# A change to a kernel

A Trainium2 kernel in raw Bass. Each change is traced through the code before it is run; then its result is given, and at the end why.

## The inputs

The reference program's inputs, by name, type and shape:

~~~text
x: float32 [32, 64, 128]
ctx_512: float32 [32, 64, 64]
itok_BxS2xS_0_7: int32 [32, 64, 64]
L0_attn_W_dkv: float32 [128, 32]
L0_attn_W_uk: float32 [32, 512]
L0_attn_W_uv: float32 [32, 512]
L0_attn_W_dq: float32 [128, 64]
L0_attn_W_uq: float32 [64, 512]
L0_attn_W_qr: float32 [64, 256]
L0_attn_W_kr: float32 [128, 32]
L0_attn_W_out: float32 [512, 128]
L0_attn_idx_wq: float32 [128, 256]
L0_attn_idx_wk: float32 [128, 64]
L0_attn_idx_w: float32 [4]
L0_attn_raw_delta: float32 [16]
L0_xattn_proj_in: float32 [8, 256, 128]
L0_xattn_proj_out: float32 [8, 128, 256]
L0_ffn_router_w: float32 [8, 128]
L0_ffn_router_b: float32 [8]
L0_ffn_w1: float32 [8, 1024, 128]
L0_ffn_b1: float32 [8, 1024]
L0_ffn_w2: float32 [8, 128, 512]
L0_ffn_b2: float32 [8, 128]
L1_attn_in_proj_w: float32 [512, 128]
L1_attn_conv_w: float32 [256, 4]
L1_attn_conv_b: float32 [256]
L1_attn_x_proj_w: float32 [40, 256]
L1_attn_dt_proj_w: float32 [256, 8]
L1_attn_dt_proj_b: float32 [256]
L1_attn_A_log: float32 [256, 16]
L1_attn_D: float32 [256]
L1_attn_conv_wb: float32 [256, 4]
L1_attn_conv_bb: float32 [256]
L1_attn_x_proj_wb: float32 [40, 256]
L1_attn_dt_proj_wb: float32 [256, 8]
L1_attn_dt_proj_bb: float32 [256]
L1_attn_A_b_log: float32 [256, 16]
L1_attn_D_b: float32 [256]
L1_attn_out_proj_w: float32 [128, 256]
L1_xattn_ln1_g: float32 [128]
L1_xattn_ln1_b: float32 [128]
L1_xattn_ln2_g: float32 [128]
L1_xattn_ln2_b: float32 [128]
L1_xattn_a1_wq: float32 [16, 128, 32]
L1_xattn_a1_wk: float32 [16, 128, 32]
L1_xattn_a1_wv: float32 [16, 128, 32]
L1_xattn_a1_li1_w: float32 [512, 128]
L1_xattn_a1_li1_b: float32 [128]
L1_xattn_a1_lnx_g: float32 [128]
L1_xattn_a1_lnx_b: float32 [128]
L1_xattn_a1_lny_g: float32 [128]
L1_xattn_a1_lny_b: float32 [128]
L1_xattn_a1_ln3_g: float32 [128]
L1_xattn_a1_ln3_b: float32 [128]
L1_xattn_a1_li2_w: float32 [128, 512]
L1_xattn_a1_li2_b: float32 [512]
L1_xattn_a1_li3_w: float32 [512, 128]
L1_xattn_a1_li3_b: float32 [128]
L1_xattn_a2_wq: float32 [16, 128, 32]
L1_xattn_a2_wk: float32 [16, 64, 32]
L1_xattn_a2_wv: float32 [16, 64, 32]
L1_xattn_a2_li1_w: float32 [512, 128]
L1_xattn_a2_li1_b: float32 [128]
L1_xattn_a2_lnx_g: float32 [128]
L1_xattn_a2_lnx_b: float32 [128]
L1_xattn_a2_lny_g: float32 [64]
L1_xattn_a2_lny_b: float32 [64]
L1_xattn_a2_ln3_g: float32 [128]
L1_xattn_a2_ln3_b: float32 [128]
L1_xattn_a2_li2_w: float32 [128, 512]
L1_xattn_a2_li2_b: float32 [512]
L1_xattn_a2_li3_w: float32 [512, 128]
L1_xattn_a2_li3_b: float32 [128]
L1_ffn_g_info: float32 [12, 2, 128]
L1_ffn_W_qkv: float32 [128, 384]
L1_ffn_W_proj: float32 [128, 128]
L1_ffn_b_proj: float32 [128]
~~~

## The kernel

This version passes the check below. Parts that the changes do not touch are left out, as marked.

~~~python
from contextlib import ExitStack, contextmanager
import numpy as np
import concourse.bass as bass
from concourse import mybir
F32 = mybir.dt.float32
BF16 = mybir.dt.bfloat16
I32 = mybir.dt.int32
ALU = mybir.AluOpType
ACT = mybir.ActivationFunctionType
AX = mybir.AxisListType.X
P = 128
SEQ = 64
NSEQ = 32
# ... lines 14 to 19 stand in the diff
BIG = float(2.0 ** 100)
EXPERTS = 8
STATE = 16
REG = 5
def rope_tables():
    half = 16
    theta = (np.float32(1.0) / np.float32(10000.0) ** (np.float32(2.0) * np.arange(half, dtype=np.float32) / np.float32(32.0)))
# ... lines 27 to 111 left out
        out[m + "li1"] = tiles(x(m + "li1_w"))
        out[m + "li2"] = x(m + "li2_w")
        out[m + "li3"] = tiles(x(m + "li3_w"))
# ... lines 115 to 122 left out
    proj = np.zeros((16, 32, P), np.float32)
# ... lines 124 to 128 left out
        "proj": tiles(proj.reshape(512, P)),
# ... lines 130 to 133 left out
def pack(parts):
# ... lines 135 to 140 left out
    for name, a in parts.items():
        rows, c, shape = where[name]
        whole[:rows, c:c + int(np.prod(shape))] = a.reshape(rows, -1)
    return whole, where
class Core:
    def __init__(self, nc, ctx):
        self.nc, self.ctx, self.sems, self.w = nc, ctx, [], {}
    def keep(self, name, shape, dt=F32):
        return self.ctx.enter_context(self.nc.sbuf_tensor(name, shape, dt))
    def sem(self, name):
        s = self.stage_ctx.enter_context(self.nc.semaphore(name))
        self.sems.append(s)
        return s
# ... lines 154 to 163 left out
class Count:
    def __init__(self, eng, sem):
        self.eng, self.sem, self.n = eng, sem, 0
    def __call__(self, ins):
        self.n += 1
        ins.then_inc(self.sem, 1)
        self.eng.wait_ge(self.sem, self.n)
def groups(ap, k=SEQ):
# ... lines 172 to 234 stand in the diff
    W = G * SEQ
    X = PAIR if regs is not None else 0
    NT = 2 if narrow else 4
    PARTS = 1 if narrow else 2
    NI = NPAIR * PARTS
    extra = lambda i: X and i % PARTS == 0
    scored, lowered, expd, maskd, normed, turned, turned_sb, mixed, mixed_sb, chain = (k.sem(f"{tag}_{s}") for s in (
        "scored", "lowered", "expd", "maskd", "normed", "turned", "turned_sb", "mixed", "mixed_sb", "chain"))
    with ExitStack() as ctx:
        sb = lambda n, s: ctx.enter_context(nc.sbuf_tensor(f"{tag}_{n}", s, F32))
# ... lines 245 to 250 left out
        block = ctx.enter_context(nc.Block())
# ... lines 252 to 255 left out
        def mix(p, b):
            bank = 4 + 2 * (p % 2) + b if narrow else 6 + b
            return k.ps[bank][:, 0:NT * SEQ].rearrange("p (t q) -> p t q", t=NT)
        @block.tensor
        def _(pe):
            def score(i):
                p, part = divmod(i, PARTS)
# ... lines 263 to 372 left out
        def _(pool):
            for i in range(NI if masked else 0):
                pool.wait_ge(expd, i + 1)
                if i >= 2:
                    pool.wait_ge(turned, i - 1)
                nc.gpsimd.tensor_tensor(groups(kept[:, i % 2, :]), groups(prob[:, i % 2, :]),
                                        w["later"].unsqueeze(1).to_broadcast([P, G, SEQ]), ALU.mult).then_inc(maskd, 1)
# ... lines 380 to 409 left out
        def _(sp):
            for name, _ in PACKS:
                sp.dma_start(k.packs[name][:, :], aps[name]).then_inc(loaded, 16)
            sp.wait_ge(loaded, 16 * len(PACKS))
    for name, _ in PACKS:
        for part, (rows, at, shape) in where[name].items():
# ... lines 416 to 422 left out
def setup(k):
# ... lines 424 to 431 left out
    k.w.update(wq0=wq, wvo0=wvo, rope=rope, decay=decay, guide=guide, foldb=foldb, maskrowb=maskrowb)
    s_pe, s_act, s_dve = k.sem("setup_pe"), k.sem("setup_act"), k.sem("setup_dve")
    with nc.sbuf_tensor("turn", [64, 8], F32) as turn, nc.sbuf_tensor("unit", [P, 4], F32) as unit, \
            nc.sbuf_tensor("ropet", [64, SEQ], F32) as ropet, nc.Block() as block:
# ... lines 436 to 479 left out
def attn0(k):
    nc, w, X = k.nc, k.w, k.X
    with ExitStack() as ctx:
        sb = lambda n, s: ctx.enter_context(nc.sbuf_tensor(f"a0_{n}", s, F32))
        lat, Q, K, V, O = sb("lat", [64, CH]), sb("q", [96, 4, BCH, 2, SEQ]), sb("k", [96, CH]), sb("v", [P, NPAIR, 32]), sb("o", [P, 2, CH])
        with nc.sbuf_tensor("a0_soft", [64, 2, CH], F32) as soft, nc.sbuf_tensor("a0_kr", [64, CH], F32) as kr:
# ... lines 486 to 490 left out
            with nc.Block() as block:
# ... lines 492 to 507 left out
                def _(act):
# ... lines 509 to 511 left out
                    for i in range(9):
                        dst = groups(K[64:96, :]) if i == 0 else Q[64:96, (i - 1) // 2, :, (i - 1) % 2, :]
# ... lines 514 to 516 left out
                        nc.scalar.activation(soft[:, i % 2, :], soft[:, i % 2, :], ACT.Ln, bias=1.0).then_inc(logd, 1)
# ... lines 518 to 522 left out
                def _(dve):
                    link = Count(dve, chain)
                    def bound(i):
                        dve.wait_ge(raw, i + 1)
                        nc.vector.tensor_scalar(soft[:, i % 2, :], bank(i)[0:64, :], 40.0, None, ALU.min).then_inc(bounded, 1)
                    bound(0)
                    for i in range(9):
                        if i + 1 < 9:
                            bound(i + 1)
                        dve.wait_ge(logd, i + 1)
                        link(nc.vector.tensor_tensor(soft[:, i % 2, :], bank(i)[0:64, :], soft[:, i % 2, :], ALU.max))
                        dst = groups(kr[:, :]) if i == 0 else Q[0:64, (i - 1) // 2, :, (i - 1) % 2, :]
                        ins = nc.vector.tensor_tensor(dst, groups(soft[:, i % 2, :]), table, ALU.mult)
# ... lines 536 to 548 stand in the diff
        "sent", "picked", "gated", "gates_sb", "hidden", "scaled"))
    NT = 2 * EXPERTS
    with ExitStack() as ctx:
        sb = lambda n, s, dt=F32: ctx.enter_context(nc.sbuf_tensor(f"moe_{n}", s, dt))
# ... lines 553 to 558 stand in the diff
        def _(sp):
            sp.dma_start(weight[:, :], k.aps["gatew"][:, cols]).then_inc(sent, 16)
            sp.dma_start(pick[:, :], k.aps["pick"][:, cols]).then_inc(sent, 16)
        @block.tensor
        def _(pe):
            def hide(i):
                if i >= 4:
                    pe.wait_ge(scaled, i - 3)
                nc.tensor.matmul(k.ps[i % 4][:, :], w["pin"][:, i * P:(i + 1) * P], X[:, :], start=True, stop=True).then_inc(hidden, 1)
            hide(0)
            hide(1)
            for e in range(EXPERTS):
# ... lines 571 to 573 left out
                for s in range(2):
                    rows = slice(64 * s, 64 * s + 64)
                    ins = nc.tensor.matmul(k.ps[4 + 2 * (e % 2) + s][:, 0:256], w["ones"][rows], mine[rows, e, :],
                                           start=True, stop=True, tile_position=(64 * s, 0))
                ins.then_inc(gated, 1)
            pe.wait_ge(gates_sb, EXPERTS)
            for i in range(NT):
# ... lines 581 to 587 stand in the diff
                act.wait_ge(gated, e + 1)
                b = 4 + 2 * (e % 2)
                dst = gate[:, e, :].rearrange("p (n s q) -> p s n q", s=2, q=SEQ)
# ... lines 591 to 596 stand in the diff
            for e in range(EXPERTS):
                nc.vector.scalar_tensor_tensor(mine[:, e, :], pick[:, :], float(e), weight[:, :], ALU.is_equal,
                                               ALU.mult).then_inc(picked, 1)
            for i in range(NT):
                dve.wait_ge(hidden, i + 1)
# ... lines 602 to 608 stand in the diff
    with ExitStack() as ctx:
        sb = lambda n, s, dt=F32: ctx.enter_context(nc.sbuf_tensor(f"ffn_{n}", s, dt))
        L, hot, eq, hot2 = (sb(n, [P, T, EXPERTS]) for n in ("l", "hot", "eq", "hot2"))
        best, second, pr, ex = (sb(n, [P, T]) for n in ("best", "second", "pr", "ex"))
        G = sb("g", [P, EXPERTS, T])
        gate, S, H, O, acc = (sb("gate", [P, EXPERTS, CH]), sb("s", [P, 2, CH]), sb("h", [P, 2, 4, CH]), sb("o", [P, 2, CH]),
                              sb("acc", [P, CH]))
        logits, chain, raised, chosen, gated, gates_sb = (k.sem(f"ffn_{s}") for s in (
            "logits", "chain", "raised", "chosen", "gated", "gates_sb"))
        with nc.Block() as block:
# ... lines 619 to 632 left out
            def _(act):
                act.wait_ge(chain, 13)
                nc.scalar.activation(ex[:, :], ex[:, :], ACT.Exp).then_inc(raised, 1)
                for e in range(EXPERTS):
                    act.wait_ge(gated, e + 1)
                    nc.scalar.activation(gate[:, e, :], k.ps[1 + e % 2][:, :], ACT.Copy).then_inc(gates_sb, 1)
            @block.vector
            def _(dve):
# ... lines 641 to 653 left out
                link(nc.vector.scalar_tensor_tensor(L[:, :, :], hot[:, :, :], -BIG, L[:, :, :], ALU.mult, ALU.add))
# ... lines 655 to 657 left out
                link(nc.vector.tensor_scalar(best[:, :], ex[:, :], 1.0, None, ALU.add))
                link(nc.vector.reciprocal(best[:, :], best[:, :]))
                link(tt(ex[:, :], ex[:, :], best[:, :], ALU.mult))
                link(tt(hot[:, :, :], hot[:, :, :], full(best), ALU.mult))
                link(tt(hot2[:, :, :], hot2[:, :, :], full(ex), ALU.mult))
# ... lines 663 to 668 stand in the diff
                def give(e):
                    pe.wait_ge(hidden, 4 * e + 4)
                    if e >= 2:
                        pe.wait_ge(weighed, e - 1)
                    for f in range(4):
                        ins = nc.tensor.matmul(k.ps[4 + e % 2][:, :], w["w2"][:, e, f, :], H[:, e % 2, f, :], start=f == 0, stop=f == 3)
                    ins.then_inc(down, 1)
                for e in range(EXPERTS):
                    for f in range(4):
                        i = 4 * e + f
                        if i >= 2:
                            pe.wait_ge(hidden, i - 1)
                        for half in range(2):
                            at = e * 1024 + (4 * half + f) * P
                            ins = nc.tensor.matmul(k.ps[2 * half + i % 2][:, :], w["w1"][:, at:at + P], X[:, :], start=True, stop=True)
                        ins.then_inc(up, 1)
# ... lines 685 to 690 stand in the diff
                    e, f = divmod(i, 4)
                    act.wait_ge(up, i + 1)
                    if i >= 2:
# ... lines 694 to 699 stand in the diff
                    dve.wait_ge(down, e + 1)
                    if e >= 2:
                        dve.wait_ge(summed, e - 1)
                    nc.vector.scalar_tensor_tensor(O[:, e % 2, :], k.ps[4 + e % 2][:, :], w["b2"][:, e:e + 1], gate[:, e, :],
                                                   ALU.add, ALU.mult).then_inc(weighed, 1)
                for e in range(EXPERTS):
                    if e >= 2:
                        dve.wait_ge(down, e - 1)
                    for f in range(4):
                        i = 4 * e + f
                        dve.wait_ge(silud, i + 1)
                        nc.vector.scalar_tensor_tensor(H[:, e % 2, f, :], k.ps[2 + i % 2][:, :], w["b1"][:, e, 4 + f:5 + f],
                                                       S[:, i % 2, :], ALU.add, ALU.mult).then_inc(hidden, 1)
# ... lines 713 to 718 stand in the diff
                    pool.wait_ge(weighed, e + 1)
                    if e == 0:
                        nc.gpsimd.tensor_copy(acc[:, :], O[:, 0, :]).then_inc(summed, 1)
# ... lines 722 to 728 stand in the diff
        sb = lambda n, s, dt=F32: ctx.enter_context(nc.sbuf_tensor(f"mb_{n}", s, dt))
        U, ZS = sb("u", [P, 2, 2, CH]), sb("zs", [P, 2, 2, CH])
        back = lambda ap: groups(ap)[:, :, ::-1]
        turned, cleared, inx, inz, padded, convd, chain, actd = (k.sem(f"mb_{s}") for s in (
            "turned", "cleared", "inx", "inz", "padded", "convd", "chain", "actd"))
        with nc.sbuf_tensor("mb_xr", [P, CH], F32) as XR, nc.sbuf_tensor("mb_pad", [P, 4, BCH, SEQ + 3], F32) as pad, \
                nc.sbuf_tensor("mb_conv", [P, 2, CH], F32) as conv, nc.Block() as block:
            @block.tensor
            def _(pe):
                for i in range(4):
                    d, t = divmod(i, 2)
                    if i == 2:
                        pe.wait_ge(turned, 1)
                    src = XR if d else X
                    nc.tensor.matmul(k.ps[i][:, :], w["inT"][:, t * P:(t + 1) * P], src[:, :], start=True, stop=True).then_inc(inx, 1)
                    nc.tensor.matmul(k.ps[4 + i][:, :], w["inT"][:, (2 + t) * P:(3 + t) * P], src[:, :], start=True,
                                     stop=True).then_inc(inz, 1)
            @block.gpsimd
            def _(pool):
                nc.gpsimd.memset(pad[:, :, :, 0:3].rearrange("p i b l -> p (i b) l"), 0.0).then_inc(cleared, 1)
# ... lines 749 to 763 left out
            def _(dve):
# ... lines 765 to 767 left out
                for i in range(4):
# ... lines 769 to 772 left out
                    cw, dst = w[f"convw{d}"], groups(conv[:, i % 2, :])
# ... lines 774 to 779 left out
        DT, DU = sb("dt", [P, 2, 2, CH]), sb("du", [P, 2, 2, CH])
        BC = sb("bc", [96, 2, CH], BF16)
        xproj, cut, rates, rated, soft = (k.sem(f"mb_{s}") for s in ("xproj", "cut", "rates", "rated", "soft"))
        bchain, achain = k.sem("mb_bchain"), k.sem("mb_achain")
        with nc.sbuf_tensor("mb_low", [104, 2, CH], F32) as low, nc.sbuf_tensor("mb_mid", [96, 2, CH], BF16) as mid, nc.Block() as block:
# ... lines 785 to 831 left out
        with nc.sbuf_tensor("mb_da", [P, 2, 2 * CH], F32) as dA, nc.sbuf_tensor("mb_dbu", [P, 2, 2 * CH], F32) as dBu, \
                nc.sbuf_tensor("mb_st", [P, 2 * CH], F32) as st, nc.sbuf_tensor("mb_hc", [P, 2, 2 * CH], F32) as hC, \
                nc.sbuf_tensor("mb_br", [P, 2, CH], F32) as bR, nc.Block() as block:
# ... lines 835 to 848 left out
                def add(i):
                    d, n = divmod(i, STATE)
                    pe.wait_ge(read, i + 1)
                    for t in range(2):
                        ins = nc.tensor.matmul(k.ps[4 + 2 * d + t][:, :], w["ident"], hC[:, i % 2, t * CH:(t + 1) * CH],
                                               start=n == 0, stop=n == STATE - 1)
                    ins.then_inc(added, 1)
# ... lines 856 to 865 left out
            def _(act):
                for i in range(NI):
# ... lines 868 to 874 left out
                    for t in range(2):
                        ins = nc.scalar.activation(dA[:, i % 2, t * CH:(t + 1) * CH], DT[:, d, t, :], ACT.Exp,
                                                   scale=w["decay"][:, d, t, n:n + 1])
                    ins.then_inc(decayed, 1)
            @block.gpsimd
            def _(pool):
                for i in range(NI):
                    d, n = divmod(i, STATE)
                    pool.wait_ge(in_sb, i + 1)
                    if i >= 2:
                        pool.wait_ge(ran, i - 1)
                    nc.gpsimd.tensor_tensor(dBu[:, i % 2, :].rearrange("p (t c) -> p t c", t=2), DU[:, d],
                                            bR[:, i % 2, :].unsqueeze(1).to_broadcast([P, 2, CH]), ALU.mult).then_inc(fed_in, 1)
            @block.vector
            def _(dve):
                for i in range(NI):
# ... lines 891 to 894 left out
                    nc.vector.tensor_tensor_scan(st[:, :], dA[:, i % 2, :], dBu[:, i % 2, :], 0.0, ALU.mult, ALU.add).then_inc(ran, 1)
                    dve.wait_ge(ran, i + 1)
                    dve.wait_ge(outs_rep, i + 1)
                    if i >= 2:
                        dve.wait_ge(added, i - 1)
# ... lines 900 to 906 stand in the diff
                for i in range(4):
# ... lines 908 to 933 stand in the diff
    bank = lambda i, dst: k.ps[i % 8][:dst.shape[0], 0:dst.shape[1]]
    with nc.Block() as block:
        @block.tensor
        def _(pe):
            for i, (dst, terms) in enumerate(jobs):
                if i >= 8:
                    pe.wait_ge(by_dve if i % 2 else by_act, (i - 8) // 2 + 1)
                for n, (a, b) in enumerate(terms):
                    ins = nc.tensor.matmul(bank(i, dst), a, b, start=n == 0, stop=n == len(terms) - 1)
                ins.then_inc(done, 1)
        @block.scalar
        def _(act):
            for i in range(0, len(jobs), 2):
                act.wait_ge(done, i + 1)
                nc.scalar.activation(jobs[i][0], bank(i, jobs[i][0]), ACT.Copy).then_inc(by_act, 1)
        @block.vector
        def _(dve):
            for i in range(1, len(jobs), 2):
                dve.wait_ge(done, i + 1)
                nc.vector.tensor_copy(jobs[i][0], bank(i, jobs[i][0])).then_inc(by_dve, 1)
def mha(k, m, tag, x, xn, yn, yrows, masked, xo, parts, outs):
    nc, w = k.nc, k.w
    y = lambda t: t[0:yrows]
    with ExitStack() as ctx:
        sb = lambda n, s: ctx.enter_context(nc.sbuf_tensor(f"{tag}_{n}", s, F32))
        O = sb("o", [P, 4, CH])
        with nc.sbuf_tensor(f"{tag}_q", [P, 4, CH], F32) as Q, nc.sbuf_tensor(f"{tag}_k", [P, 4, CH], F32) as K, \
                nc.sbuf_tensor(f"{tag}_v", [P, NPAIR, 512], F32) as V:
            jobs = [(Q[:, t, :], [(w[m + "wq"][:, t * P:(t + 1) * P], xn[:, :])]) for t in range(4)]
            jobs += [(K[:, t, :], [(w[m + "wk"][:, t * P:(t + 1) * P], y(yn)[:, :])]) for t in range(4)]
# ... lines 964 to 1009 stand in the diff
    names = ("queried", "squared", "summed", "rooted", "aligned", "similar", "kept")
    queried, squared, summed, rooted, aligned, similar, kept = (k.sem(f"si_{s}") for s in names)
    cols = bass.ds(k.chunk * CH, CH)
    with nc.sbuf_tensor("si_sq", [P, CH], F32) as sq, nc.sbuf_tensor("si_r", [P, CH], F32) as root, nc.Block() as block:
        @block.tensor
        def _(pe):
            nc.tensor.matmul(k.ps[0][:, :], w["qnat"], X[:, :], start=True, stop=True).then_inc(queried, 1)
            pe.wait_ge(squared, 1)
            nc.tensor.matmul(k.ps[1][:, :], w["heads8"], sq[:, :], start=True, stop=True).then_inc(summed, 1)
            pe.wait_ge(aligned, 1)
            nc.tensor.matmul(k.ps[2][0:2, :], w["guide"][:, :], root[:, :], start=True, stop=True).then_inc(similar, 1)
        @block.scalar
        def _(act):
            act.wait_ge(queried, 1)
            nc.scalar.activation(sq[:, :], k.ps[0][:, :], ACT.Square).then_inc(squared, 1)
            act.wait_ge(summed, 1)
            nc.scalar.activation(root[:, :], k.ps[1][:, :], ACT.Ln).then_inc(rooted, 1)
            act.wait_ge(rooted, 1)
            nc.scalar.activation(root[:, :], root[:, :], ACT.Exp, scale=-0.5).then_inc(rooted, 1)
        @block.sync
        def _(sp):
            sp.dma_start(k.final[:, cols], X[:, :]).then_inc(kept, 16)
            sp.wait_ge(kept, 16)
        @block.vector
        def _(dve):
            dve.wait_ge(rooted, 2)
            nc.vector.tensor_tensor(root[:, :], root[:, :], k.ps[0][:, :], ALU.mult).then_inc(aligned, 1)
            dve.wait_ge(similar, 1)
            nc.vector.tensor_copy(k.sim[:, cols], k.ps[2][0:2, :])
def last(k):
# ... lines 1040 to 1042 left out
    with k.stage():
        chain, cleared = k.sem("cl_chain"), k.sem("cl_cleared")
        with nc.sbuf_tensor("cl_span", [2, 4], F32) as span, nc.Block() as block:
            @block.gpsimd
            def _(pool):
                nc.gpsimd.memset(Qx[:, :, :, :].rearrange("p t b c -> p (t b c)"), 0.0)
# ... lines 1049 to 1060 left out
    with nc.Fori(0, NCH) as chunk:
        with k.stage():
            cols = bass.ds(chunk * CH, CH)
            with ExitStack() as ctx:
                sb = lambda n, s: ctx.enter_context(nc.sbuf_tensor(f"la_{n}", s, F32))
                O, X, Z = sb("o", [P, 4, CH]), k.X, k.Z
                qm, km = (ctx.enter_context(nc.sbuf_tensor(f"la_{n}", [2, CH], BF16)) for n in ("qm", "km"))
                with nc.sbuf_tensor("la_q", [P, 4, CH], F32) as Q, nc.sbuf_tensor("la_k", [P, 4, CH], F32) as K, \
                        nc.sbuf_tensor("la_v", [P, NPAIR, 512], F32) as V:
# ... lines 1070 to 1072 left out
                        def _(sp):
                            sp.dma_start(X[:, :], k.final[:, cols]).then_inc(fetched, 16)
                            sp.wait_ge(fetched, 16)
                        @block.vector
                        def _(dve):
                            link = Count(dve, mchain)
                            ts = nc.vector.tensor_scalar
                            ts(qm[:, :], k.sim[:, cols], w["qa"], w["qc"], ALU.mult, ALU.add)
                            link(ts(km[:, :], k.sim[:, cols], w["ka"], w["kc"], ALU.mult, ALU.add))
                            nc.vector.memset(seqs(km)[:, :, 0:REG], 0.0)
                    wide = w["wide"]
                    tile = lambda n, t: wide[:, n, t * P:(t + 1) * P]
                    jobs = [(Q[:, t, :], [(tile(0, t), X[:, :]), (k.w["maskrowb"][:, :], qm[:, :])]) for t in range(4)]
                    jobs += [(K[:, t, :], [(tile(1, t), X[:, :]), (k.w["maskrowb"][:, :], km[:, :])]) for t in range(4)]
                    jobs += [(V[:, p, :], [(X[:, p * PAIR:(p + 1) * PAIR], wide[:, 2, :])]) for p in range(NPAIR)]
                    project(k, "la_in", jobs)
                    with nc.Block() as block:
                        @block.vector
                        def _(dve):
                            for j in range(4):
                                rows = slice(32 * j, 32 * j + 32)
                                src = Q[rows, :, :].rearrange("p t (b q) -> p t b q", q=SEQ)[:, :, :, 0:REG]
# ... lines 1095 to 1106 stand in the diff
                def _(sp):
                    sp.dma_start(k.aps["out"][:, cols], k.X[:, :]).then_inc(stored, 16)
                    sp.wait_ge(stored, 16)
STAGES = [attn0, moe, ffn, mamba, cross, similarity]
def build(nc, where, aps, upto=99):
    with ExitStack() as ctx:
        k = Core(nc, ctx)
        psum = ctx.enter_context(nc.psum_tensor("psum", [P, 8, 512], F32))
        k.ps_all = psum
        k.ps = [psum[:, i, :] for i in range(8)]
# ... lines 1117 to 1121 left out
        k.X, k.Z = k.keep("X", [P, CH]), k.keep("Z", [P, CH])
# ... lines 1123 to 1130 left out
                    def _(sp):
                        sp.dma_start(k.X[:, :], aps["xT"][:, bass.ds(chunk * CH, CH)]).then_inc(sent, 16)
                        sp.wait_ge(sent, 16)
                    @block.scalar
                    def _(act):
                        nc.scalar.preload_act_table_set("natural_log_exp_and_others")
# ... lines 1137 to 1144 left out
                        def _(sp):
                            sp.dma_start(aps["out"][:, bass.ds(chunk * CH, CH)], k.X[:, :]).then_inc(stored, 16)
                            sp.wait_ge(stored, 16)
# ... lines 1148 to 1154 left out
    for name, parts in PACKS:
# ... lines 1156 to 1158 left out
    for n, src in (("gatew", a["ctx_512"]), ("pick", a["itok_BxS2xS_0_7"])):
# ... lines 1160 to 1168 left out
~~~

## The check

Each version is built for the chip and then run in the instruction-level simulator with its race detector on. The run must end, and the outputs must be finite and agree with the reference within bounds. A version can fail by a data race, a semaphore race, a deadlock, NaN or inf, wrong values, a read of memory that it has not written, or a refusal by the build. The simulator fills memory that was never written with NaN and refuses most reads of bytes that still belong to an earlier tile.

## Change 1, to the kernel above

~~~diff
--- before.py
+++ after.py
@@ -14,6 +14,7 @@
 TOK = SEQ * NSEQ
 CH = 512
 NCH = TOK // CH
+HALF = CH // 2
 BCH = CH // SEQ
 PAIR = 2 * SEQ
 NPAIR = CH // PAIR
@@ -172,63 +173,67 @@
     return ap.rearrange("p (g k) -> p g k", k=k)
 def spread(ap, n):
     return ap.unsqueeze(2).to_broadcast([ap.shape[0], ap.shape[1], n])
-def layer_norm(k, tag, outs, src=None, total=None, rows=P, halves=2):
-    nc, w = k.nc, k.w
-    center, mean = (w["center"], w["mean"]) if rows == P else (w["center64"], w["mean64"])
-    n = CH // halves
-    summed, centered, squared, meaned, rooted, chain = (k.sem(f"{tag}_{s}") for s in (
-        "summed", "centered", "squared", "meaned", "rooted", "chain"))
-    with ExitStack() as ctx:
-        sq = ctx.enter_context(nc.sbuf_tensor(f"{tag}_sq", [rows, CH], F32))
-        rstd = ctx.enter_context(nc.sbuf_tensor(f"{tag}_rstd", [rows, CH], F32))
-        tmp = ctx.enter_context(nc.sbuf_tensor(f"{tag}_tmp", [rows, CH], F32))
-        z = total["z"] if total else src
-        block = ctx.enter_context(nc.Block())
-        cut = lambda t, h: t[0:rows, h * n:(h + 1) * n]
-        cps = lambda h: k.ps[h][0:rows, 0:n]
-        vps = lambda h: k.ps[2 + h][0:rows, 0:n]
-        @block.tensor
-        def _(pe):
-            for h in range(halves):
-                if total:
-                    pe.wait_ge(summed, h + 1)
-                nc.tensor.matmul(cps(h), center[0:rows], cut(z, h), start=True, stop=True).then_inc(centered, 1)
-            for h in range(halves):
-                pe.wait_ge(squared, h + 1)
-                nc.tensor.matmul(vps(h), mean[0:rows], cut(sq, h), start=True, stop=True).then_inc(meaned, 1)
-        @block.scalar
-        def _(act):
-            for h in range(halves):
-                act.wait_ge(centered, h + 1)
-                nc.scalar.activation(cut(sq, h), cps(h), ACT.Square).then_inc(squared, 1)
-            for h in range(halves):
-                act.wait_ge(meaned, h + 1)
-                nc.scalar.activation(cut(rstd, h), vps(h), ACT.Ln, bias=w["eps"][0:rows]).then_inc(rooted, 1)
-                act.wait_ge(rooted, 2 * h + 1)
-                nc.scalar.activation(cut(rstd, h), cut(rstd, h), ACT.Exp, scale=-0.5).then_inc(rooted, 1)
-        @block.vector
-        def _(dve):
-            link = Count(dve, chain)
-            for h in range(halves if total else 0):
-                parts = total["parts"]
-                for i, part in enumerate(parts):
-                    dst = cut(z, h)
-                    first = cut(total["psum"], h) if i == 0 else dst
-                    if i == 0 and total.get("bias") is not None:
-                        ins = nc.vector.scalar_tensor_tensor(dst, first, total["bias"], cut(part, h), ALU.add, ALU.add)
-                    else:
-                        ins = nc.vector.tensor_tensor(dst, first, cut(part, h), ALU.add)
-                    if i + 1 < len(parts):
-                        link(ins)
-                ins.then_inc(summed, 1)
-            for h in range(halves):
-                dve.wait_ge(rooted, 2 * h + 2)
-                for dst, gain, shift in outs:
-                    if gain is None:
-                        nc.vector.tensor_tensor(cut(dst, h), cps(h), cut(rstd, h), ALU.mult)
-                    else:
-                        link(nc.vector.scalar_tensor_tensor(cut(tmp, h), cps(h), gain, cut(rstd, h), ALU.mult, ALU.mult))
-                        link(nc.vector.tensor_scalar(cut(dst, h), cut(tmp, h), shift, None, ALU.add))
+class Norm:
+    def __init__(self, k, ctx, tag, z, outs, rows=P, banks=(0, 1, 2, 3)):
+        self.k, self.z, self.outs, self.rows, self.banks = k, z, outs, rows, banks
+        self.centered, self.squared, self.meaned, self.rooted, self.chain = (k.sem(f"{tag}_{s}") for s in (
+            "centered", "squared", "meaned", "rooted", "chain"))
+        self.sq, self.rstd = (ctx.enter_context(k.nc.sbuf_tensor(f"{tag}_{n}", [rows, CH], F32))
+                              for n in ("sq", "rstd"))
+        self.links = 0
+    def cut(self, t, h):
+        return t[0:self.rows, h * HALF:(h + 1) * HALF]
+    def bank(self, i):
+        return self.k.ps[self.banks[i]][0:self.rows, 0:HALF]
+    def center(self, pe, h):
+        w = self.k.w["center" if self.rows == P else "center64"]
+        self.k.nc.tensor.matmul(self.bank(h), w, self.cut(self.z, h), start=True, stop=True).then_inc(self.centered, 1)
+    def square(self, act, h):
+        act.wait_ge(self.centered, h + 1)
+        self.k.nc.scalar.activation(self.cut(self.sq, h), self.bank(h), ACT.Square).then_inc(self.squared, 1)
+    def mean(self, pe, h):
+        w = self.k.w["mean" if self.rows == P else "mean64"]
+        pe.wait_ge(self.squared, h + 1)
+        self.k.nc.tensor.matmul(self.bank(2 + h), w, self.cut(self.sq, h), start=True, stop=True).then_inc(self.meaned, 1)
+    def root(self, act, h):
+        eps = self.k.w["eps"][0:self.rows]
+        act.wait_ge(self.meaned, h + 1)
+        self.k.nc.scalar.activation(self.cut(self.rstd, h), self.bank(2 + h), ACT.Ln, bias=eps).then_inc(self.rooted, 1)
+        act.wait_ge(self.rooted, 2 * h + 1)
+        self.k.nc.scalar.activation(self.cut(self.rstd, h), self.cut(self.rstd, h), ACT.Exp, scale=-0.5).then_inc(self.rooted, 1)
+    def out(self, dve, h):
+        vec = self.k.nc.vector
+        dve.wait_ge(self.rooted, 2 * h + 2)
+        for dst, gain, shift in self.outs:
+            if gain is None:
+                ins = vec.tensor_tensor(self.cut(dst, h), self.bank(h), self.cut(self.rstd, h), ALU.mult)
+            else:
+                vec.scalar_tensor_tensor(self.cut(dst, h), self.bank(h), gain, self.cut(self.rstd, h), ALU.mult,
+                                         ALU.mult).then_inc(self.chain, 1)
+                self.links += 1
+                dve.wait_ge(self.chain, self.links)
+                ins = vec.tensor_scalar(self.cut(dst, h), self.cut(dst, h), shift, None, ALU.add)
+        return ins
+class Sum:
+    def __init__(self, k, tag, z, first, parts, bias=None):
+        self.k, self.z, self.first, self.parts, self.bias = k, z, first, parts, bias
+        self.summed, self.chain, self.links = k.sem(f"{tag}_summed"), k.sem(f"{tag}_schain"), 0
+    def add(self, dve, h):
+        vec = self.k.nc.vector
+        dst = self.z[:, h * HALF:(h + 1) * HALF]
+        for i, part in enumerate(self.parts):
+            part = part[:, h * HALF:(h + 1) * HALF]
+            if i == 0 and self.bias is not None:
+                ins = vec.scalar_tensor_tensor(dst, self.first(h), self.bias, part, ALU.add, ALU.add)
+            else:
+                ins = vec.tensor_tensor(dst, self.first(h) if i == 0 else dst, part, ALU.add)
+            if i + 1 < len(self.parts):
+                ins.then_inc(self.chain, 1)
+                self.links += 1
+                dve.wait_ge(self.chain, self.links)
+        ins.then_inc(self.summed, 1)
+    def wait(self, eng, h):
+        eng.wait_ge(self.summed, h + 1)
 def attention(k, tag, q, key, v, scale, narrow, out, masked=False, regs=None):
     nc, w = k.nc, k.w
     G = 8
@@ -536,13 +541,39 @@
                         ins.then_inc(turned, 1)
                         dve.wait_ge(turned, i + 1)
         attention(k, "a0a", Q, K, V, float(96 ** -0.5), True, O)
-        done = k.sem("a0_out")
-        with nc.Block() as block:
-            @block.tensor
-            def _(pe):
-                for t in range(2):
-                    nc.tensor.matmul(k.ps[7][:, :], w["wvo0"][:, t, :], O[:, t, :], start=t == 0, stop=t == 1)
-    layer_norm(k, "a0n", [(X, None, None)], total={"z": k.Z, "psum": k.ps[7], "parts": [X]})
+        product_and_norm(k, "a0n", lambda h: [(w["wvo0"][:, t, :], O[:, t, h * HALF:(h + 1) * HALF]) for t in range(2)], X, None)
+def product_and_norm(k, tag, terms, x, bias):
+    nc = k.nc
+    with ExitStack() as ctx:
+        done = k.sem(f"{tag}_done")
+        norm = Norm(k, ctx, tag, k.Z, [(x, None, None)])
+        total = Sum(k, tag, k.Z, lambda h: k.ps[6 + h][:, 0:HALF], [x], bias)
+        block = ctx.enter_context(nc.Block())
+        @block.tensor
+        def _(pe):
+            for h in range(2):
+                t = terms(h)
+                for i, (a, b) in enumerate(t):
+                    ins = nc.tensor.matmul(k.ps[6 + h][:, 0:HALF], a, b, start=i == 0, stop=i == len(t) - 1)
+                ins.then_inc(done, 1)
+            for h in range(2):
+                total.wait(pe, h)
+                norm.center(pe, h)
+            for h in range(2):
+                norm.mean(pe, h)
+        @block.scalar
+        def _(act):
+            for h in range(2):
+                norm.square(act, h)
+            for h in range(2):
+                norm.root(act, h)
+        @block.vector
+        def _(dve):
+            for h in range(2):
+                dve.wait_ge(done, h + 1)
+                total.add(dve, h)
+            for h in range(2):
+                norm.out(dve, h)
 def moe(k):
     nc, w, X = k.nc, k.w, k.X
     sent, picked, gated, gates_sb, hidden, scaled = (k.sem(f"moe_{s}") for s in (
@@ -553,6 +584,9 @@
         weight, pick = sb("weight", [P, 256]), sb("pick", [P, 256], I32)
         mine = sb("mine", [P, EXPERTS, 256])
         gate, H = sb("gate", [P, EXPERTS, CH]), sb("h", [P, 4, CH])
+        norm = Norm(k, ctx, "moen", k.Z, [(X, None, None)])
+        total = Sum(k, "moen", k.Z, lambda h: k.ps[7][:, h * HALF:(h + 1) * HALF], [X])
+        out = k.sem("moe_out")
         block = ctx.enter_context(nc.Block())
         cols = bass.ds(k.chunk * 256, 256)
         @block.sync
@@ -581,7 +615,13 @@
                 if i + 2 < NT:
                     hide(i + 2)
                 pe.wait_ge(scaled, i + 1)
-                nc.tensor.matmul(k.ps[7][:, :], w["pout"][:, i // 2, i % 2, :], H[:, i % 4, :], start=i == 0, stop=i == NT - 1)
+                ins = nc.tensor.matmul(k.ps[7][:, :], w["pout"][:, i // 2, i % 2, :], H[:, i % 4, :], start=i == 0, stop=i == NT - 1)
+            ins.then_inc(out, 1)
+            for h in range(2):
+                total.wait(pe, h)
+                norm.center(pe, h)
+            for h in range(2):
+                norm.mean(pe, h)
         @block.scalar
         def _(act):
             for e in range(EXPERTS):
@@ -591,6 +631,10 @@
                 for s in range(2):
                     ins = nc.scalar.activation(dst[:, s], groups(k.ps[b + s][:, 0:256]), ACT.Copy)
                 ins.then_inc(gates_sb, 1)
+            for h in range(2):
+                norm.square(act, h)
+            for h in range(2):
+                norm.root(act, h)
         @block.vector
         def _(dve):
             dve.wait_ge(sent, 32)
@@ -602,7 +646,11 @@
                 dve.wait_ge(gates_sb, i // 2 + 1)
                 nc.vector.scalar_tensor_tensor(H[:, i % 4, :], k.ps[i % 4][:, :], 0.0, gate[:, i // 2, :], ALU.max,
                                                ALU.mult).then_inc(scaled, 1)
-    layer_norm(k, "moen", [(X, None, None)], total={"z": k.Z, "psum": k.ps[7], "parts": [X]})
+            dve.wait_ge(out, 1)
+            for h in range(2):
+                total.add(dve, h)
+            for h in range(2):
+                norm.out(dve, h)
 def ffn(k):
     nc, w, X = k.nc, k.w, k.X
     T = CH // P
@@ -663,6 +711,8 @@
                 tt(G[:, :, :].rearrange("p e t -> p t e"), hot[:, :, :], hot2[:, :, :], ALU.add).then_inc(chosen, 1)
         up, silud, hidden, down, weighed, summed = (k.sem(f"ffn_{s}") for s in (
             "up", "silud", "hidden", "down", "weighed", "summed"))
+        norm = Norm(k, ctx, "ffnn", k.Z, [(X, None, None)])
+        total = Sum(k, "ffnn", k.Z, lambda h: acc[:, h * HALF:(h + 1) * HALF], [X])
         with nc.Block() as block:
             @block.tensor
             def _(pe):
@@ -685,6 +735,11 @@
                     if e:
                         give(e - 1)
                 give(EXPERTS - 1)
+                for h in range(2):
+                    total.wait(pe, h)
+                    norm.center(pe, h)
+                for h in range(2):
+                    norm.mean(pe, h)
             @block.scalar
             def _(act):
                 for i in range(4 * EXPERTS):
@@ -694,6 +749,10 @@
                         act.wait_ge(hidden, i - 1)
                     nc.scalar.activation(S[:, i % 2, :], k.ps[i % 2][:, :], ACT.Silu, bias=w["b1"][:, e, f:f + 1]).then_inc(silud, 1)
                 nc.scalar.preload_act_table_set("natural_log_exp_and_others")
+                for h in range(2):
+                    norm.square(act, h)
+                for h in range(2):
+                    norm.root(act, h)
             @block.vector
             def _(dve):
                 def weigh(e):
@@ -713,6 +772,11 @@
                     if e:
                         weigh(e - 1)
                 weigh(EXPERTS - 1)
+                dve.wait_ge(summed, EXPERTS)
+                for h in range(2):
+                    total.add(dve, h)
+                for h in range(2):
+                    norm.out(dve, h)
             @block.gpsimd
             def _(pool):
                 for e in range(EXPERTS):
@@ -722,7 +786,6 @@
                     else:
                         pool.wait_ge(summed, e)
                         nc.gpsimd.tensor_tensor(acc[:, :], acc[:, :], O[:, e % 2, :], ALU.add).then_inc(summed, 1)
-        layer_norm(k, "ffnn", [(X, None, None)], total={"z": k.Z, "psum": acc, "parts": [X]})
 def mamba(k):
     nc, w, X = k.nc, k.w, k.X
     with ExitStack() as ctx:
@@ -900,7 +963,8 @@
                     nc.vector.tensor_tensor(hC[:, i % 2, :].rearrange("p (t c) -> p t c", t=2),
                                             st[:, :].rearrange("p (t c) -> p t c", t=2),
                                             k.ps[2 + i % 2][:, :].unsqueeze(1).to_broadcast([P, 2, CH]), ALU.mult).then_inc(read, 1)
-        skipped, gatedy, outd, dchain = (k.sem(f"mb_{s}") for s in ("skipped", "gatedy", "outd", "dchain"))
+        skipped, gatedy, gated0, outd, dchain = (k.sem(f"mb_{s}") for s in ("skipped", "gatedy", "gated0", "outd", "dchain"))
+        norm = Norm(k, ctx, "mbn", k.Z, [(X, None, None)])
         with nc.Block() as block:
             @block.vector
             def _(dve):
@@ -908,26 +972,40 @@
                     d, t = divmod(i, 2)
                     nc.vector.scalar_tensor_tensor(DU[:, d, t, :], U[:, d, t, :], w[f"dskip{d}"][:, t:t + 1], k.ps[4 + i][:, :],
                                                    ALU.mult, ALU.add).then_inc(skipped, 1)
+                    if t:
+                        dve.wait_ge(skipped, i + 1)
+                        nc.vector.tensor_tensor(DU[:, d, t, :], DU[:, d, t, :], ZS[:, d, t, :], ALU.mult).then_inc(gatedy, 1)
                 link = Count(dve, dchain)
                 dve.wait_ge(outd, 1)
                 link(nc.vector.tensor_tensor(k.Z[:, :], k.ps[0][:, :], X[:, :], ALU.add))
                 dve.wait_ge(outd, 2)
-                link(nc.vector.tensor_tensor(groups(k.Z[:, :]), groups(k.Z[:, :]), back(k.ps[1][:, :]), ALU.add))
+                nc.vector.tensor_tensor(groups(k.Z[:, :]), groups(k.Z[:, :]), back(k.ps[1][:, :]), ALU.add).then_inc(dchain, 1)
+                for h in range(2):
+                    norm.out(dve, h)
             @block.gpsimd
             def _(pool):
-                for i in range(4):
-                    d, t = divmod(i, 2)
-                    pool.wait_ge(skipped, i + 1)
-                    nc.gpsimd.tensor_tensor(DU[:, d, t, :], DU[:, d, t, :], ZS[:, d, t, :], ALU.mult).then_inc(gatedy, 1)
+                for d in range(2):
+                    pool.wait_ge(skipped, 2 * d + 1)
+                    nc.gpsimd.tensor_tensor(DU[:, d, 0, :], DU[:, d, 0, :], ZS[:, d, 0, :], ALU.mult).then_inc(gated0, 1)
             @block.tensor
             def _(pe):
                 for i in range(4):
                     d, t = divmod(i, 2)
-                    pe.wait_ge(gatedy, i + 1)
+                    pe.wait_ge(gatedy if t else gated0, d + 1)
                     ins = nc.tensor.matmul(k.ps[d][:, :], w["outT"][:, t, :], DU[:, d, t, :], start=t == 0, stop=t == 1)
                     if t:
                         ins.then_inc(outd, 1)
-    layer_norm(k, "mbn", [(X, None, None)], src=k.Z)
+                pe.wait_ge(dchain, 2)
+                for h in range(2):
+                    norm.center(pe, h)
+                for h in range(2):
+                    norm.mean(pe, h)
+            @block.scalar
+            def _(act):
+                for h in range(2):
+                    norm.square(act, h)
+                for h in range(2):
+                    norm.root(act, h)
 def project(k, tag, jobs):
     nc = k.nc
     done, by_act, by_dve = (k.sem(f"{tag}_{s}") for s in ("done", "by_act", "by_dve"))
@@ -964,46 +1042,116 @@
             jobs += [(V[:, p, :], [(y(yn)[:, p * PAIR:(p + 1) * PAIR], w[m + "wv"])]) for p in range(NPAIR)]
             project(k, f"{tag}_in", jobs)
             attention(k, f"{tag}_at", Q, K, V, float(32 ** -0.5), False, O, masked=masked)
-        with nc.Block() as block:
-            @block.tensor
-            def _(pe):
+        mha_tail(k, m, tag, O, x, xo, parts, outs)
+def mha_tail(k, m, tag, O, x, xo, parts, outs):
+    nc, w = k.nc, k.w
+    with ExitStack() as ctx:
+        hn = ctx.enter_context(nc.sbuf_tensor(f"{tag}_hn", [P, CH], F32))
+        H = ctx.enter_context(nc.sbuf_tensor(f"{tag}_h", [P, 4, CH], F32))
+        half = lambda t, h: t[..., h * HALF:(h + 1) * HALF]
+        sums = lambda h: k.ps[6 + h][:, 0:HALF]
+        hide = lambda h, f: k.ps[(4, 2)[f // 2] + h][:, f % 2 * HALF:(f % 2 + 1) * HALF]
+        norm1 = Norm(k, ctx, f"{tag}_n3", xo, [(hn, w[m + "ln3_g"], w[m + "ln3_b"])])
+        norm2 = Norm(k, ctx, f"{tag}_n4", k.Z, outs)
+        sum1 = Sum(k, f"{tag}_n3", xo, sums, [x], w[m + "li1_b"])
+        sum2 = Sum(k, f"{tag}_n4", k.Z, sums, [xo] + parts, w[m + "li3_b"])
+        mixed, normed, up, gelud, down = (k.sem(f"{tag}_{s}") for s in ("li1d", "normed", "up", "gelud", "down"))
+        block = ctx.enter_context(nc.Block())
+        both = range(2)
+        @block.tensor
+        def _(pe):
+            for h in both:
                 for t in range(4):
-                    nc.tensor.matmul(k.ps[7][:, :], w[m + "li1"][:, t, :], O[:, t, :], start=t == 0, stop=t == 3)
-    with nc.sbuf_tensor(f"{tag}_hn", [P, CH], F32) as hn, nc.sbuf_tensor(f"{tag}_h", [P, 4, CH], F32) as H:
-        layer_norm(k, f"{tag}_n3", [(hn, w[m + "ln3_g"], w[m + "ln3_b"])],
-                   total={"z": xo, "psum": k.ps[7], "bias": w[m + "li1_b"], "parts": [x]})
-        up, gelud = k.sem(f"{tag}_up"), k.sem(f"{tag}_gelud")
-        with nc.Block() as block:
-            @block.tensor
-            def _(pe):
+                    ins = nc.tensor.matmul(sums(h), w[m + "li1"][:, t, :], half(O[:, t, :], h), start=t == 0, stop=t == 3)
+                ins.then_inc(mixed, 1)
+            for h in both:
+                sum1.wait(pe, h)
+                norm1.center(pe, h)
+            for h in both:
+                norm1.mean(pe, h)
+            for h in both:
+                pe.wait_ge(normed, h + 1)
                 for f in range(4):
-                    nc.tensor.matmul(k.ps[f][:, :], w[m + "li2"][:, f * P:(f + 1) * P], hn[:, :], start=True, stop=True).then_inc(up, 1)
+                    nc.tensor.matmul(hide(h, f), w[m + "li2"][:, f * P:(f + 1) * P], half(hn, h), start=True,
+                                     stop=True).then_inc(up, 1)
+            for h in both:
                 for f in range(4):
-                    pe.wait_ge(gelud, f + 1)
-                    nc.tensor.matmul(k.ps[7][:, :], w[m + "li3"][:, f, :], H[:, f, :], start=f == 0, stop=f == 3)
-            @block.scalar
-            def _(act):
+                    pe.wait_ge(gelud, 4 * h + f + 1)
+                    ins = nc.tensor.matmul(sums(h), w[m + "li3"][:, f, :], half(H[:, f, :], h), start=f == 0, stop=f == 3)
+                ins.then_inc(down, 1)
+            for h in both:
+                sum2.wait(pe, h)
+                norm2.center(pe, h)
+            for h in both:
+                norm2.mean(pe, h)
+        @block.scalar
+        def _(act):
+            for h in both:
+                norm1.square(act, h)
+            for h in both:
+                norm1.root(act, h)
+            for h in both:
                 for f in range(4):
-                    act.wait_ge(up, f + 1)
-                    nc.scalar.activation(H[:, f, :], k.ps[f][:, :], ACT.Gelu, bias=w[m + "li2_b"][:, f:f + 1]).then_inc(gelud, 1)
-                nc.scalar.preload_act_table_set("natural_log_exp_and_others")
-    layer_norm(k, f"{tag}_n4", outs, total={"z": k.Z, "psum": k.ps[7], "bias": w[m + "li3_b"], "parts": [xo] + parts})
+                    act.wait_ge(up, 4 * h + 2 * (f // 2) + 2)
+                    nc.scalar.activation(half(H[:, f, :], h), hide(h, f), ACT.Gelu, bias=w[m + "li2_b"][:, f:f + 1]).then_inc(gelud, 1)
+            nc.scalar.preload_act_table_set("natural_log_exp_and_others")
+            for h in both:
+                norm2.square(act, h)
+            for h in both:
+                norm2.root(act, h)
+        @block.vector
+        def _(dve):
+            for h in both:
+                dve.wait_ge(mixed, h + 1)
+                sum1.add(dve, h)
+            for h in both:
+                norm1.out(dve, h).then_inc(normed, 1)
+            for h in both:
+                dve.wait_ge(down, h + 1)
+                sum2.add(dve, h)
+            for h in both:
+                norm2.out(dve, h)
+def norms(k, jobs):
+    nc = k.nc
+    with ExitStack() as ctx:
+        all_ = [Norm(k, ctx, tag, z, outs, rows, tuple(range(4 * i, 4 * i + 4))) for i, (tag, z, outs, rows) in enumerate(jobs)]
+        block = ctx.enter_context(nc.Block())
+        @block.tensor
+        def _(pe):
+            for h in range(2):
+                for n in all_:
+                    n.center(pe, h)
+            for h in range(2):
+                for n in all_:
+                    n.mean(pe, h)
+        @block.scalar
+        def _(act):
+            for h in range(2):
+                for n in all_:
+                    n.square(act, h)
+            for h in range(2):
+                for n in all_:
+                    n.root(act, h)
+        @block.vector
+        def _(dve):
+            for h in range(2):
+                for n in all_:
+                    n.out(dve, h)
 def cross(k):
     nc, w, X = k.nc, k.w, k.X
     with ExitStack() as ctx:
         sb = lambda n, s: ctx.enter_context(nc.sbuf_tensor(f"ca_{n}", s, F32))
         x1, x3, xn, yn, xo, context = (sb(n, [P, CH]) for n in ("x1", "x3", "xn", "yn", "xo", "context"))
+        norms(k, [("ca1", X, [(x1, w["ln1_g"], w["ln1_b"])], P)])
         sent = k.sem("ca_sent")
+        norms(k, [("ca2", x1, [(xn, w["a1_lnx_g"], w["a1_lnx_b"]), (yn, w["a1_lny_g"], w["a1_lny_b"])], P)])
         with nc.Block() as block:
             @block.sync
             def _(sp):
                 sp.dma_start(context[0:64, :], k.aps["ctxT"][:, bass.ds(k.chunk * CH, CH)]).then_inc(sent, 16)
                 sp.wait_ge(sent, 16)
-        layer_norm(k, "ca1", [(x1, w["ln1_g"], w["ln1_b"])], src=X)
-        layer_norm(k, "ca2", [(xn, w["a1_lnx_g"], w["a1_lnx_b"]), (yn, w["a1_lny_g"], w["a1_lny_b"])], src=x1)
         mha(k, "a1_", "ca3", x1, xn, yn, P, True, xo, [x1], [(x3, w["ln2_g"], w["ln2_b"])])
-        layer_norm(k, "ca4", [(xn, w["a2_lnx_g"], w["a2_lnx_b"])], src=x3)
-        layer_norm(k, "ca5", [(yn, w["a2_lny_g"], w["a2_lny_b"])], src=context, rows=64)
+        norms(k, [("ca4", x3, [(xn, w["a2_lnx_g"], w["a2_lnx_b"])], P), ("ca5", context, [(yn, w["a2_lny_g"], w["a2_lny_b"])], 64)])
         mha(k, "a2_", "ca6", x3, xn, yn, 64, False, xo, [x3, X], [(X, None, None)])
 def similarity(k):
     nc, w, X = k.nc, k.w, k.X
@@ -1095,12 +1243,8 @@
                                 nc.vector.tensor_scalar(Qx[rows, :, :, REG * j:REG * j + REG], src, w["negclass"][rows],
                                                         None, ALU.add)
                     attention(k, "la_at", Q, K, V, float(8 ** -0.5), False, O, regs=Qx)
-                with nc.Block() as block:
-                    @block.tensor
-                    def _(pe):
-                        for t in range(4):
-                            nc.tensor.matmul(k.ps[7][:, :], w["proj"][:, t, :], O[:, t, :], start=t == 0, stop=t == 3)
-                layer_norm(k, "lan", [(X, None, None)], total={"z": Z, "psum": k.ps[7], "bias": w["projb"], "parts": [X]})
+                product_and_norm(k, "lan", lambda h: [(w["proj"][:, t, :], O[:, t, h * HALF:(h + 1) * HALF]) for t in range(4)],
+                                 X, w["projb"])
             stored = k.sem("stored")
             with nc.Block() as block:
                 @block.sync
~~~

### Trace

1. The diff in order.
   - Adds `HALF = CH // 2` = 256.
   - Replaces `layer_norm` by `Norm` (buffers `sq`, `rstd`; semaphores `centered`, `squared`, `meaned`, `rooted`, `chain`; four banks) and `Sum` (`summed`, `schain`). `tmp` is gone and the gain path works in place.
   - `attn0`: `product_and_norm`, products in banks 6 and 7, norm in banks 0-3.
   - `moe`: sum and norm appended to its block, new semaphore `out`.
   - `ffn`: the same, with `acc` as first operand.
   - `mamba`: half of the gating moves from Pool to DVE, new `gated0`; norm appended.
   - `mha`: tail rewritten as one block, banks 0-7.
   - `norms`: several norms in one block; `cross` reordered.
   - `last`: `product_and_norm` with `projb`.

2. `Norm` alone, banks (0,1,2,3). `center` h=0,1 writes banks 0,1; `square` waits `centered` 1,2; `mean` waits `squared` 1,2 and writes banks 2,3; `root` waits `meaned` 1,2. Within `root`, h=0 takes `rooted` to 1, waits 1, then to 2; h=1 waits 3 and ends at 4. `out` waits 2 and 4. Can PE write a bank while ACT or DVE reads it? `mean` h=1 writes bank 3 while ACT reads bank 2. DVE reads bank 0 in `out` only after `rooted` 2, which follows both squares on ACT's FIFO. No shared bank.

3. Gain path: `scalar_tensor_tensor` writes `dst` and increments `chain`, then `dve.wait_ge(self.chain, self.links)`, then `tensor_scalar` reads and writes `dst`. The Trainium skill's VectorE page says a same-engine read after write needs a semaphore, and this wait is it. For `ca2` with two outs `links` runs 1,2,3,4. Input and output coincide exactly, with no shifted overlap. Dropping `tmp` costs nothing.

4. `Sum`: with one part, the only instruction increments `summed`. With parts `[xo, x3, X]`, `schain` goes 1,2 for h=0 and 3,4 for h=1, each waited before the next read of `dst`; the third increments `summed`. PE `wait(h)` needs h+1, so `center` h=0 reads columns 0-255 while DVE writes 256-511. Disjoint bytes.

5. `product_and_norm`: PE fills bank 6, `done` 1, then bank 7, `done` 2. DVE reads bank 6 while PE may write bank 7: separate banks. X half 0 is rewritten in `out(0)` after `rooted` 2, which follows `summed` 1, so the DVE read of X half 0 is finished. `O` belongs to the outer ExitStack and is still live in both callers. The lambdas take `h` as a parameter and `t` in the list, so no late binding.

6. `moe`: the last `pout` matmul, i=15, carries `out`. DVE waits 1 and reads halves of bank 7. Is PE possibly still writing bank 7? No, it next writes bank 0, after `summed` 1. Were banks 0-3 still being read by DVE? PE waited `scaled` 16 before i=15. Gate copies from banks 4-7 ended before `pe.wait_ge(gates_sb, EXPERTS)`. X is last read by `hide(15)`, before `out`. The added 4 KiB sits over 34 KiB of buffers, below `ffn`'s 42 KiB of large ones.

7. `ffn`: Pool takes `summed` to 1 at e=0 and to 8 at e=7; DVE waits 8, then reads `acc`. The semaphore of `Sum` is `ffnn_summed`, a different name. Bank 0 was read by Silu; DVE's `hidden` waits `silud`, and the last `give` waits `hidden` 32, so banks 0-3 are free. `weigh(7)` reads bank 5, unused by the norm. The preload of the Ln/Exp set precedes the squares. Closed.

8. `mamba` gating. i=0: DVE writes `DU[:,0,0]`, `skipped` 1; Pool, waiting 1, scales it, `gated0` 1. i=1: `skipped` 2, DVE waits 2, scales `DU[:,0,1]`, `gatedy` 1. i=2: `skipped` 3 releases Pool's second trip, `2*1+1`. i=3: `skipped` 4, `gatedy` 2. PE waits `gated0` 1, `gatedy` 1, `gated0` 2, `gatedy` 2 in turn. Each semaphore has one incrementing engine, so no wait can be met by a foreign increment.

9. `mamba` sum: the first add reads bank 0, `dchain` 1, waited. The second reads bank 1 and Z, `dchain` 2, no DVE wait. Does DVE touch Z or X too early? Its next instruction waits `rooted` 2, which needs `centered`, which needs `pe.wait_ge(dchain, 2)`. PE's overwrite of banks 0 and 1 also follows that wait. Closed.

10. `mha_tail`, first half. `li1` uses banks 6,7; `sum1` reads 6 at `mixed` 1 while PE writes 7. `norm1` writes `hn`; the returned `tensor_scalar` increments `normed`. Banks for `hide`: h=0 gives f=0,1 bank 4 and f=2,3 bank 2; h=1 gives banks 5 and 3. Is bank 2 still read by `root(0)`? `normed` 1 follows `rooted` 2, which ends that read. Bank 3 is free at `normed` 2.

11. Gelu reads a bank holding two columns ranges. Could PE write f=1 while ACT reads f=0? The wait is `4*h + 2*(f//2) + 2`: values 2,2,4,4,6,6,8,8, so both matmuls of the bank are done. `start=True` on the second clears only bits; the PSUM page says data stays, and neither accumulates further. During Gelu on 4 and 2, PE writes 5 and 3.

12. `li3`: `gelud` waits 1..8; bank 6 was read by `sum1.add(0)`, before `normed` 1. `down` 1 lets DVE read bank 6 while PE fills bank 7. `norm2` takes banks 0,1, read last by `norm1.out`, before `normed` 1 and 2; banks 2,3 were read by Gelu, all counted by `gelud` 8 before the last `li3`. Any deadlock? PE waits `sum2` which waits `down`, incremented earlier on PE. None.

13. Space in the tail: `hn` 2, `H` 8, two norms 8, 18 KiB, after Q, K, V (24 KiB) are released. `half` uses `t[..., a:b]` on a handle and on slices; the printed lines do not show how the builder indexes an Ellipsis, so nothing is concluded against it.

14. `norms` in `cross`: `ca4` takes banks 0-3, `ca5` banks 4-7, with separate semaphores. `ca5` reads `context[0:64]`, loaded in an earlier block that waits `sent` 16. `x1` is written by the `ca1` block before `ca2` reads it. `center64` is now passed whole; its definition is left out, but the old use `center[0:rows]` with a 64-partition output fits a 64-row view.

15. Forecast: no fault stands. The riskiest new access is `hide` reusing banks 2 and 3 under two Gelus per bank; it is closed by `pe.wait_ge(normed, h + 1)` and `act.wait_ge(up, 4 * h + 2 * (f // 2) + 2)`. Remaining doubt lies with omitted definitions and the Ellipsis index. The version is expected to pass.

Verdict before the run: it passes the check (chance of passing: 84 in 100).

### Result

The version passed the check.

## Why change 1 passed

A near version failed with a data race:

~~~text
RaceCondition: Single-core race (core 0)
WRITE(ca2_tmp) without proper synchronization with prior op READ(ca2_tmp) which is DVE instruction #278, but this WRITE is only synchronized with DVE instructions through #277.
Prior Instruction I-2579 : DVE TensorScalarPtr wait:S[ca2_chain]>=1 out=[dt.float32@ca_xn_set:[[512, 128], [1, 256]]] in=[dt.float32@ca2_tmp_set:[[512, 128], [1, 256]], dt.float32@pack_cross_set+3083:[[6172, 128], [1, 1]]] op0=AluOpType.add reverse0=False op1=AluOpType.bypass reverse1=False apply_transpose=False is_tensor_scalar_addr=False is_scalar_tensor_tensor=False is_tensor_tensor_scan=False negate_second_output=False 
[cut]
~~~

From that version to this one:

~~~diff
--- before.py
+++ after.py
@@ -179,6 +179,6 @@
         self.centered, self.squared, self.meaned, self.rooted, self.chain = (k.sem(f"{tag}_{s}") for s in (
             "centered", "squared", "meaned", "rooted", "chain"))
-        self.sq, self.rstd, self.tmp = (ctx.enter_context(k.nc.sbuf_tensor(f"{tag}_{n}", [rows, CH], F32))
-                                        for n in ("sq", "rstd", "tmp"))
+        self.sq, self.rstd = (ctx.enter_context(k.nc.sbuf_tensor(f"{tag}_{n}", [rows, CH], F32))
+                              for n in ("sq", "rstd"))
         self.links = 0
     def cut(self, t, h):
@@ -209,9 +209,9 @@
                 ins = vec.tensor_tensor(self.cut(dst, h), self.bank(h), self.cut(self.rstd, h), ALU.mult)
             else:
-                vec.scalar_tensor_tensor(self.cut(self.tmp, h), self.bank(h), gain, self.cut(self.rstd, h), ALU.mult,
+                vec.scalar_tensor_tensor(self.cut(dst, h), self.bank(h), gain, self.cut(self.rstd, h), ALU.mult,
                                          ALU.mult).then_inc(self.chain, 1)
                 self.links += 1
                 dve.wait_ge(self.chain, self.links)
-                ins = vec.tensor_scalar(self.cut(dst, h), self.cut(self.tmp, h), shift, None, ALU.add)
+                ins = vec.tensor_scalar(self.cut(dst, h), self.cut(dst, h), shift, None, ALU.add)
         return ins
 class Sum:
~~~

The easiest place to break was the gain path of `Norm.out` when one norm has two outputs, as `ca2` does with `xn` and `yn`. In this version the product goes to `self.cut(dst, h)`, then `dve.wait_ge(self.chain, self.links)` orders it before the `tensor_scalar` that reads and rewrites the same bytes. Each output has its own buffer, so the next output's first write touches nothing that the unwaited `tensor_scalar` still reads.

The near version put the product in the shared `self.tmp`. Its wait covered the product only; the `tensor_scalar` reading `ca2_tmp` for `ca_xn` carried no increment, and the next output's product overwrote `ca2_tmp`. The message says exactly this: a WRITE of `ca2_tmp` not synchronized with the READ by DVE instruction #278, only through #277. The reader is printed as I-2579, with output `ca_xn`, over 256 columns; the writer is cut off, and is likely the `yn` product of the same half.

The deciding rule comes from the message: on DVE, a write without proper synchronization with a prior read of the same bytes counts as a race, even though both are on the same engine. The old `layer_norm` also shared `tmp`, but protected it with `link(...)` around the `tensor_scalar`.

The trace in hindsight. The forecast was right. Step 3 decided it: it followed `chain` through 1,2,3,4 for `ca2` and closed the read after write in `dst`. It is incomplete on one point: "Dropping `tmp` costs nothing" is true, but dropping it is what removes the write-after-read between the two outputs, which the step did not see. Step 13 adds up: 2 + 8 + 8 is 18 KiB. Step 11's waits recount to 2,2,4,4,6,6,8,8. One clause of step 6 is too broad: `hide(15)` is the last read of X on PE only, since `total.add` reads X on DVE after `out`, ordered before the rewrite through `summed` and `rooted`. Steps 13 and 14 left the Ellipsis index and `center64` open, and the pass settles both for the build and the simulator; step 13's space also rested on no printed total. Behaviour on the chip is not run.

To carry over. When a helper that loops over several outputs loses a wait after its last instruction, check whether a scratch buffer is shared between trips: the next trip's write needs an order after the previous trip's read, even on one engine.
